# Interleaving the two score passes by half head in the layer 1 attention (TensorE and VectorE step order)

A Trainium2 kernel in raw Bass, reviewed for correctness before it was run.

## The reference

~~~python
import numpy as np
import jax
import jax.numpy as jnp
def _softmax(x, axis=-1):
    return jax.nn.softmax(x, axis=axis)
def _gelu(x):
    return jax.nn.gelu(x, approximate=True)
def _silu(x):
    return jax.nn.silu(x)
def _sigmoid(x):
    return jax.nn.sigmoid(x)
def _layernorm(x, axis=-1, eps=1e-05):
    m = jnp.mean(x, axis=axis, keepdims=True)
    v = jnp.var(x, axis=axis, keepdims=True)
    return (x - m) / jnp.sqrt(v + eps)
def _scatter_add(tgt, idx, src, axis=0):
    return tgt.at[idx].add(src)
def _segment_sum(src, seg, n):
    return jax.ops.segment_sum(src, seg, n)
kernel_name = 'mk_macaron_d2_jaxref_r8_038523'
def setup_inputs(seed: int=0):
    np.random.seed(seed)
    _w = jnp.asarray
    def _L0_attn_setup():
        import jax, jax.numpy as jnp
        import numpy as np
        HEADS = 16
        key = jax.random.key(seed)
        k1, k2, k3 = jax.random.split(key, 3)
        b, n, c = (4, 512, 128)
        x = jax.random.normal(k1, (b, n, c), dtype=jnp.float32)
        qkv_w = jax.random.normal(k2, (c, c), dtype=jnp.float32) * c ** (-0.5)
        temp = jnp.ones((HEADS, 1), dtype=jnp.float32)
        out_w = jax.random.normal(k3, (c, c), dtype=jnp.float32) * c ** (-0.5)
        out_b = jnp.zeros((c,), dtype=jnp.float32)
        return {'x': x, 'qkv_w': qkv_w, 'temp': temp, 'out_w': out_w, 'out_b': out_b}
    _L0_attn_in = _L0_attn_setup()
    def _L0_ffn_setup():
        import jax, jax.numpy as jnp
        import numpy as np
        D_MODEL = 128
        D_FF = 512
        N_EXPERTS = 4
        key = jax.random.key(seed)
        ks = jax.random.split(key, 8)
        s_in = 1.0 / np.sqrt(D_MODEL)
        s_ff = 1.0 / np.sqrt(D_FF)
        x = jax.random.normal(ks[0], (4, 256, D_MODEL), dtype=jnp.float32)
        W1 = jax.random.uniform(ks[1], (N_EXPERTS, D_MODEL, D_FF), jnp.float32, -s_in, s_in)
        b1 = jax.random.uniform(ks[2], (N_EXPERTS, D_FF), jnp.float32, -s_in, s_in)
        W2 = jax.random.uniform(ks[3], (N_EXPERTS, D_FF, D_MODEL), jnp.float32, -s_ff, s_ff)
        b2 = jax.random.uniform(ks[4], (N_EXPERTS, D_MODEL), jnp.float32, -s_ff, s_ff)
        Wg = jax.random.uniform(ks[5], (D_MODEL, N_EXPERTS), jnp.float32, -s_in, s_in)
        bg = jax.random.uniform(ks[6], (N_EXPERTS,), jnp.float32, -s_in, s_in)
        return {'x': x, 'W1': W1, 'b1': b1, 'W2': W2, 'b2': b2, 'Wg': Wg, 'bg': bg}
    _L0_ffn_in = _L0_ffn_setup()
    def _L1_attn_setup():
        import jax, jax.numpy as jnp
        import numpy as np
        NUM_HEADS = 16
        ROPE_BASE = 10000.0
        ROPE_SCALE = 3.0
        def _rope_tables(L, head_dim, dtype):
            theta = 1.0 / ROPE_BASE ** (jnp.arange(0, head_dim, 2, dtype=jnp.float32) / head_dim) * ROPE_SCALE
            ang = jnp.arange(L, dtype=jnp.float32)[:, None] * theta[None, :]
            return (jnp.cos(ang).astype(dtype), jnp.sin(ang).astype(dtype))
        def _apply_rope(t, cos, sin):
            B, H, L, D = t.shape
            tr = t.reshape(B, H, L, D // 2, 2)
            real, imag = (tr[..., 0], tr[..., 1])
            c = cos[None, None, :, :]
            s = sin[None, None, :, :]
            out_real = real * c - imag * s
            out_imag = real * s + imag * c
            return jnp.stack([out_real, out_imag], axis=-1).reshape(B, H, L, D)
        key = jax.random.key(seed)
        k1, k2, k3 = jax.random.split(key, 3)
        B, L, C = (4, 256, 128)
        std = 1.0 / np.sqrt(C)
        x = jax.random.normal(k1, (B, L, C), dtype=jnp.float32)
        w_qkv = jax.random.normal(k2, (C, 3 * C), dtype=jnp.float32) * std
        w_proj = jax.random.normal(k3, (C, C), dtype=jnp.float32) * std
        b_proj = jnp.zeros((C,), dtype=jnp.float32)
        return {'x': x, 'w_qkv': w_qkv, 'w_proj': w_proj, 'b_proj': b_proj}
    _L1_attn_in = _L1_attn_setup()
    def _L1_ffn_setup():
        import jax, jax.numpy as jnp
        import numpy as np
        DMODEL = 128
        N_EXPERTS = 32
        EXPERT_SIZE = 64
        N_HEADS = 4
        WEIGHT_SCALE = 1.0
        key = jax.random.key(seed)
        k0, k1, k2, k3 = jax.random.split(key, 4)
        x = jax.random.normal(k0, (2, 256, DMODEL), dtype=jnp.float32)
        expert_sel = jax.random.normal(k1, (N_EXPERTS, DMODEL), dtype=jnp.float32) * DMODEL ** (-0.5)
        keys = jax.random.normal(k2, (N_EXPERTS, DMODEL, EXPERT_SIZE), dtype=jnp.float32) * DMODEL ** (-0.5)
        values = jax.random.normal(k3, (N_EXPERTS, EXPERT_SIZE, DMODEL), dtype=jnp.float32) * (N_EXPERTS * EXPERT_SIZE) ** (-0.5)
        return {'x': x, 'expert_sel': expert_sel, 'keys': keys, 'values': values}
    _L1_ffn_in = _L1_ffn_setup()
    _d = {'L0_attn_x': _L0_attn_in['x'], 'L0_attn_qkv_w': _L0_attn_in['qkv_w'], 'L0_attn_temp': _L0_attn_in['temp'], 'L0_attn_out_w': _L0_attn_in['out_w'], 'L0_attn_out_b': _L0_attn_in['out_b'], 'L0_ffn_W1': _L0_ffn_in['W1'], 'L0_ffn_b1': _L0_ffn_in['b1'], 'L0_ffn_W2': _L0_ffn_in['W2'], 'L0_ffn_b2': _L0_ffn_in['b2'], 'L0_ffn_Wg': _L0_ffn_in['Wg'], 'L0_ffn_bg': _L0_ffn_in['bg'], 'L1_attn_w_qkv': _L1_attn_in['w_qkv'], 'L1_attn_w_proj': _L1_attn_in['w_proj'], 'L1_attn_b_proj': _L1_attn_in['b_proj'], 'L1_ffn_expert_sel': _L1_ffn_in['expert_sel'], 'L1_ffn_keys': _L1_ffn_in['keys'], 'L1_ffn_values': _L1_ffn_in['values']}
    _x0 = _d['L0_attn_x']
    _d['L0_attn_x'] = jax.random.normal(jax.random.fold_in(jax.random.key(seed), 1), (16, 512, 128), dtype=_x0.dtype)
    del _x0
    return _d
def reference(L0_attn_x, L0_attn_qkv_w, L0_attn_temp, L0_attn_out_w, L0_attn_out_b, L0_ffn_W1, L0_ffn_b1, L0_ffn_W2, L0_ffn_b2, L0_ffn_Wg, L0_ffn_bg, L1_attn_w_qkv, L1_attn_w_proj, L1_attn_b_proj, L1_ffn_expert_sel, L1_ffn_keys, L1_ffn_values):
    def _L0_attn_ref(x, qkv_w, temp, out_w, out_b):
        import jax, jax.numpy as jnp
        import numpy as np
        HEADS = 16
        b, n, c = x.shape
        h = HEADS
        d = c // h
        w = jnp.einsum('bnc,oc->bno', x, qkv_w).reshape(b, n, h, d).transpose(0, 2, 1, 3)
        norm = jnp.sqrt(jnp.sum(w * w, axis=-2, keepdims=True))
        w_normed = w / jnp.maximum(norm, 1e-12)
        s = jnp.sum(w_normed * w_normed, axis=-1) * temp[None, :, :]
        pi = jax.nn.softmax(s, axis=1)
        pi_norm = pi / (jnp.sum(pi, axis=-1, keepdims=True) + 1e-08)
        dots = jnp.einsum('bhn,bhnd->bhd', pi_norm, w * w)
        attn = 1.0 / (1.0 + dots)
        out = -w * pi[..., None] * attn[:, :, None, :]
        out = out.transpose(0, 2, 1, 3).reshape(b, n, c)
        return jnp.einsum('bnc,oc->bno', out, out_w) + out_b
    def _L0_ffn_ref(x, W1, b1, W2, b2, Wg, bg):
        import jax, jax.numpy as jnp
        import numpy as np
        D_MODEL = 128
        D_FF = 512
        N_EXPERTS = 4
        gate_logits = jnp.einsum('bld,de->ble', x, Wg) + bg
        idx = jnp.argmax(jax.nn.softmax(gate_logits, axis=-1), axis=-1)
        h = jnp.einsum('bld,edf->belf', x, W1) + b1[None, :, None, :]
        h = jax.nn.gelu(h, approximate=False)
        y = jnp.einsum('belf,efd->beld', h, W2) + b2[None, :, None, :]
        onehot = jax.nn.one_hot(idx, N_EXPERTS, dtype=x.dtype)
        out = jnp.einsum('beld,ble->bld', y, onehot)
        return out
    def _L1_attn_ref(x, w_qkv, w_proj, b_proj):
        import jax, jax.numpy as jnp
        import numpy as np
        NUM_HEADS = 16
        ROPE_BASE = 10000.0
        ROPE_SCALE = 3.0
        def _rope_tables(L, head_dim, dtype):
            theta = 1.0 / ROPE_BASE ** (jnp.arange(0, head_dim, 2, dtype=jnp.float32) / head_dim) * ROPE_SCALE
            ang = jnp.arange(L, dtype=jnp.float32)[:, None] * theta[None, :]
            return (jnp.cos(ang).astype(dtype), jnp.sin(ang).astype(dtype))
        def _apply_rope(t, cos, sin):
            B, H, L, D = t.shape
            tr = t.reshape(B, H, L, D // 2, 2)
            real, imag = (tr[..., 0], tr[..., 1])
            c = cos[None, None, :, :]
            s = sin[None, None, :, :]
            out_real = real * c - imag * s
            out_imag = real * s + imag * c
            return jnp.stack([out_real, out_imag], axis=-1).reshape(B, H, L, D)
        B, L, C = x.shape
        H = NUM_HEADS
        D = C // H
        scale = D ** (-0.5)
        qkv = (x @ w_qkv).reshape(B, L, 3, H, D).transpose(2, 0, 3, 1, 4)
        q, k, v = (qkv[0], qkv[1], qkv[2])
        cos, sin = _rope_tables(L, D, x.dtype)
        q = _apply_rope(q, cos, sin)
        k = _apply_rope(k, cos, sin)
        attn = jnp.einsum('bhqd,bhkd->bhqk', q, k) * scale
        attn = jax.nn.softmax(attn, axis=-1)
        out = jnp.einsum('bhqk,bhkd->bhqd', attn, v)
        out = out.transpose(0, 2, 1, 3).reshape(B, L, C)
        return out @ w_proj + b_proj
    def _L1_ffn_ref(x, expert_sel, keys, values):
        import jax, jax.numpy as jnp
        import numpy as np
        DMODEL = 128
        N_EXPERTS = 32
        EXPERT_SIZE = 64
        N_HEADS = 4
        WEIGHT_SCALE = 1.0
        B, S, D = x.shape
        xt = x.reshape(-1, D)
        N = xt.shape[0]
        sel_logits = jnp.einsum('nd,ed->ne', xt, expert_sel)
        gates = jax.nn.sigmoid(sel_logits)
        sel_val, sel_idx = jax.lax.top_k(gates, N_HEADS)
        gate_full = jnp.zeros_like(gates).at[jnp.arange(N)[:, None], sel_idx].set(sel_val)
        scores = jax.nn.relu(jnp.einsum('nd,edf->nef', xt, keys))
        scores = scores * gate_full[:, :, None]
        out = jnp.einsum('nef,efv->nv', scores, values)
        return out.reshape(B, S, -1)
    x = L0_attn_x
    x = x + 0.5 * _L0_ffn_ref(_layernorm(x, axis=-1), L0_ffn_W1, L0_ffn_b1, L0_ffn_W2, L0_ffn_b2, L0_ffn_Wg, L0_ffn_bg)
    x = x + _L0_attn_ref(_layernorm(x, axis=-1), L0_attn_qkv_w, L0_attn_temp, L0_attn_out_w, L0_attn_out_b)
    x = x + 0.5 * _L0_ffn_ref(_layernorm(x, axis=-1), L0_ffn_W1, L0_ffn_b1, L0_ffn_W2, L0_ffn_b2, L0_ffn_Wg, L0_ffn_bg)
    x = x + 0.5 * _L1_ffn_ref(_layernorm(x, axis=-1), L1_ffn_expert_sel, L1_ffn_keys, L1_ffn_values)
    x = x + _L1_attn_ref(_layernorm(x, axis=-1), L1_attn_w_qkv, L1_attn_w_proj, L1_attn_b_proj)
    x = x + 0.5 * _L1_ffn_ref(_layernorm(x, axis=-1), L1_ffn_expert_sel, L1_ffn_keys, L1_ffn_values)
    return x
_drawn_inputs = setup_inputs
def setup_inputs(seed=0):
    import zlib
    import numpy as np
    out = dict(_drawn_inputs(seed))
    spreads = {'L0_attn_temp': (1.0, 0.2), 'L0_attn_out_b': (0.0, 0.1), 'L1_attn_b_proj': (0.0, 0.1)}
    factors = {}
    for name, (base, spread) in spreads.items():
        noise = np.random.default_rng([zlib.crc32(name.encode()), seed]).standard_normal(out[name].shape)
        drawn = base * np.exp(spread * noise) if base else spread * noise
        out[name] = jnp.asarray(drawn.astype(out[name].dtype))
    for name, factor in factors.items():
        out[name] = (out[name] * factor).astype(out[name].dtype)
    return out
~~~

## The kernel before

This version passed the check below.

Parts that the change does not touch are left out, as marked.

~~~python
from contextlib import ExitStack
import numpy as np
import concourse.bass as bass
from concourse import mybir
ALU = mybir.AluOpType
ACT = mybir.ActivationFunctionType
AXX = mybir.AxisListType.X
F32 = mybir.dt.float32
F32R = mybir.dt.float32r
BF16 = mybir.dt.bfloat16
FP16 = mybir.dt.float16
P = 128
D = 128
BATCH, SEQ = 16, 512
BLK = SEQ // P
TILES = BATCH
PAIRS = TILES // 2
HEADS, HD = 16, 8
E0, FF0 = 4, 512
FB0 = FF0 // P
E1, FF1 = 32, 64
FB1 = E1 * FF1 // P
PER1 = P // FF1
TOP1 = 4
LEAD = 3
BIG = 3.0e38
LN_EPS = 1e-5
GROUPS, HPG = 4, 4
VC = 3 * HD + 1
SCALE = HD ** -0.5
POOL_FB = (2, 5, 8, 11, 14)
POOL_KB = 2
AHEAD = 5
EARLY = 3
FIRST = (0, 0, TILES, 0, 0, TILES)
KIND = (0, 1, 0, 3, 4, 3)
HP = 2
def token_constants():
# ... lines 39 to 73 left out
    theta = (np.float32(1.0) / np.float32(10000.0) ** (np.arange(0, HD, 2, dtype=np.float32) / np.float32(HD))
             * np.float32(3.0)).astype(np.float32)
    ang = (np.arange(SEQ, dtype=np.float32)[:, None] * theta[None, :]).astype(np.float32)
    cos, sin = np.cos(ang.astype(np.float64)), np.sin(ang.astype(np.float64))
    col = np.arange(SEQ)
    pos = BLK * (col % P) + col // P
    ch = np.arange(P) % HD
    sign = np.where(ch % 2 == 0, -1.0, 1.0)[:, None]
    c["cos"] = np.ascontiguousarray(cos[pos][:, ch // 2].T.astype(np.float32))
    c["sin"] = np.ascontiguousarray((sin[pos][:, ch // 2].T * sign).astype(np.float32))
    return c
def macaron(nc, x_in, w, const, out):
    whole = ExitStack()
    with whole:
        def sem(name):
            return whole.enter_context(nc.semaphore(name))
        def persistent(name, shape, dt=F32):
            return whole.enter_context(nc.sbuf_tensor(name, shape, dt))
        ps = whole.enter_context(nc.psum_tensor("ps", [P, 8, 512], F32))
# ... lines 93 to 109 left out
        def early_sb(name, shape, dt=F32):
            return early.enter_context(nc.sbuf_tensor(name, shape, dt))
# ... lines 112 to 121 left out
        equal = early_sb("equal", [P, BLK, E0])
        first = early_sb("first", [P, BLK])
        onehot = early_sb("onehot", [P, BLK, 3 * E0], BF16)
        half_hot = [early_sb(f"half_hot{b}", [P, BLK, E0]) for b in range(2)]
# ... lines 126 to 132 left out
        with ExitStack() as once_own:
            bias_f = once_own.enter_context(nc.sbuf_tensor("bias_f", [P, 2, 512], F32))
            bias_p = once_own.enter_context(nc.sbuf_tensor("bias_p", [P, 3, 2, 512], BF16))
            bias_r = once_own.enter_context(nc.sbuf_tensor("bias_r", [P, 2, 2, 512], F32))
        ffn0_own = ExitStack()
        def ffn0_sb(name, shape, dt=F32):
            return ffn0_own.enter_context(nc.sbuf_tensor(name, shape, dt))
# ... lines 140 to 145 left out
        def att0_sb(name, shape, dt=F32):
            return att0_own.enter_context(nc.sbuf_tensor(name, shape, dt))
# ... lines 148 to 164 left out
        def ffn1_memory():
            with ExitStack() as own:
                def sb(name, shape, dt=F32):
                    return own.enter_context(nc.sbuf_tensor(name, shape, dt))
# ... lines 169 to 180 left out
        def late_sb(name, shape, dt=F32):
            return late.enter_context(nc.sbuf_tensor(name, shape, dt))
# ... lines 183 to 197 left out
        with ExitStack() as once_own:
            stage_l = [once_own.enter_context(nc.sbuf_tensor(f"stage_l{b}", [P, 2048], F32)) for b in range(2)]
        prob = late_sb("prob", [P, HP, BLK, SEQ])
        prob_lo = late_sb("prob_lo", [P, HP, BLK, SEQ], FP16)
        v32 = late_sb("v32", [P, BLK, D])
# ... lines 203 to 238 left out
        def over_tiles(eng, ph, head, body):
# ... lines 240 to 244 left out
            body(t0 + TILES - 2, 0, True)
            body(t0 + TILES - 1, 1, False)
        def barrier(eng, n):
            eng.drain().then_inc(phase_end, 1)
            eng.wait_ge(phase_end, 4 * n)
        FFN0_PH, FFN1_PH = (0, 2), (3, 5)
        TR, SM = 0, 1
# ... lines 252 to 254 left out
        WT, SC, PT, PR, YA = 1, 2, 3, 4, 5
        PASS1, PASS2, OB, MISC = 0, 2, 6, 7
        def prob_hi(s):
            return prob[:, s].bitcast(BF16).rearrange("p b (n two) -> p b n two", two=2)[:, :, :, 1]
        def wide(bank, rows=P, dt=F32):
            v = ps[0:rows, bank, :]
# ... lines 261 to 308 left out
        def _(pool):
# ... lines 310 to 315 left out
            def rstd_of(ph):
                def head(t, p):
                    ve = sig(ph, "var_eps")
                    pass_wait(pool, sig(ph, "meanvar"), t + 1)
                    pool.tensor_scalar(var_eps[:], meanvar[:, :, 1], LN_EPS, None, ALU.add).then_inc(ve, 1)
                    pool.wait_ge(ve, t + 1)
                    pool.tensor_tensor(rstd[:], var_eps[:], neg_half[:], ALU.pow).then_inc(sig(ph, "rstd"), 1)
# ... lines 323 to 342 left out
            for ph in (3, 4, 5):
# ... lines 344 to 349 left out
                else:
# ... lines 351 to 355 left out
                    def value_part(t, p, i):
# ... lines 357 to 359 left out
                        if i == 0:
                            vc.tile(t)
# ... lines 362 to 373 left out
                    def step4(t, p, h, more):
                        n, q = t + 1, 1 - p
                        if h == 3 and more:
                            rstd_of(4)(n, q)
                        pool.wait_ge(sig(4, "prob"), t * 2 * HEADS + 2 * h + 2)
                        s, kb = h % HP, slice(BLK - POOL_KB, BLK)
                        pool.tensor_tensor(prob_lo[:, s, kb], prob[:, s, kb], prob_hi(s)[:, kb],
                                           ALU.subtract).then_inc(sig(4, "lo_pool"), 1)
                        if 6 <= h < 11 and more:
# ... lines 383 to 398 left out
        def _(act):
# ... lines 400 to 480 left out
            def attention1():
# ... lines 482 to 500 left out
                def exps(t, h):
                    s = h % HP
                    for half in range(2):
                        act.wait_ge(sig(ph, "st"), t * 2 * HEADS + 2 * h + half + 1)
                        b0 = PASS2 + 2 * half
                        act.activation(prob[:, s, 2 * half:2 * half + 2, :], ps[:, b0:b0 + 2, :], ACT.Exp,
                                       scale=SCALE).then_inc(sig(ph, "prob"), 1)
                def project(t):
                    act.wait_ge(sig(ph, "oT"), t + 1)
                    copy(oT[:], wide(MISC)).then_inc(sig(ph, "oT_sb"), 1)
                def step(t, p, h, more, before=None):
                    n, q = t + 1, 1 - p
                    exps(t, h)
                    if h == 0:
                        key_pads(t, 2)
                    if h == 1:
                        queries(t, 2, q_st[:, 0, :], "qs")
                        if before is not None:
                            project(before)
                    if h == 3:
                        queries(t, 1, q_sh[:, 1, :], "qsh")
# ... lines 522 to 554 left out
                def body(t, p, more):
                    for h in range(EARLY, HEADS):
                        step(t, p, h, more)
                    if more:
                        for h in range(EARLY):
                            step(t + 1, 1 - p, h, True, before=t)
                    else:
                        project(t)
# ... lines 563 to 576 left out
        def _(dve):
# ... lines 578 to 630 left out
            for k in range(2):
                once.step(dve.tensor_scalar(bias_r[:, 0, k], bias_p[:, 0, k], small[:, 3 * k:3 * k + 1], None,
                                            ALU.mult))
                once.settle()
# ... lines 635 to 638 left out
                once.step(dve.scalar_tensor_tensor(out=bias_m[:, k], in0=bias_p[:, 2, k],
                                                   scalar=small[:, 3 * k + 2:3 * k + 3],
                                                   in1=bias_r[:, 1, k], op0=ALU.mult, op1=ALU.add))
            once.step(dve.tensor_scalar(ones3[:], ones3[:], small[:, 11:12], None, ALU.add))
            once.step(dve.tensor_tensor(temp_ind[:], temp_b[:], small[:, 16:16 + HEADS], ALU.mult))
            unstage(0, (flat(sel_expert[:]),))
# ... lines 645 to 652 left out
            def ffn0(ph):
                rc = Chain(dve, sig(ph, "route_steps"), 8)
                ac = Chain(dve, sig(ph, "add_steps"), BLK * E0)
                def route(t, p):
                    rc.tile(t)
# ... lines 658 to 669 left out
                    rc.settle()
                    rc.step(dve.tensor_reduce(first[:], equal[:], AXX, ALU.max))
                    rc.settle()
                    rc.step(dve.tensor_tensor(logit[:], equal[:], first[:].unsqueeze(2).broadcast_to(bc),
                                              ALU.is_equal))
                    rc.settle()
                    rc.step(dve.tensor_scalar(half_hot[p][:], logit[:], 0.5, None, ALU.mult))
                    for k in range(3):
                        last = copy(onehot[:, :, E0 * k:E0 * k + E0], logit[:])
# ... lines 679 to 709 left out
                def body(t, p, more):
                    n, q = t + 1, 1 - p
                    ac.tile(t)
# ... lines 713 to 731 left out
            def ffn1(ph):
                m = ffn1_mem
                rc = Chain(dve, sig(ph, "route_steps"), 11)
                def top(t, p):
                    rc.tile(t)
# ... lines 737 to 796 left out
            def attention0():
# ... lines 798 to 800 left out
                def head(t, p):
# ... lines 802 to 804 left out
                    hc.tile(t)
                    dve.wait_ge(sig(ph, "wsq"), t + 1)
                    hc.step(dve.tensor_scalar(inv2[:], norm2[:], 1e-24, None, ALU.max))
                    hc.settle()
                    hc.step(dve.reciprocal(inv2[:], inv2[:]))
                    hc.settle()
                    hc.step(dve.tensor_scalar(norm_ind[:], temp_ind[:], inv2[:], None, ALU.mult))
                    hc.settle()
                    dve.sem_inc(sig(ph, "norm_ind"), 1)
# ... lines 814 to 829 left out
                def body(t, p, more):
                    bc_.tile(t)
                    dve.wait_ge(sig(ph, "pi_sum"), t + 1)
                    bc_.step(dve.tensor_tensor_reduce(out=prod[:], in0=wsq[p][:], in1=pi_rows[:], scale=1.0,
                                                      scalar=0.0, op0=ALU.mult, op1=ALU.add,
                                                      accum_out=dots[:, 0:1]))
                    bc_.step(dve.tensor_scalar(dots[:, 1:2], pi_sum[:], 1e-8, None, ALU.add))
                    bc_.settle()
                    bc_.step(dve.reciprocal(dots[:, 2:3], dots[:, 1:2]))
                    bc_.settle()
                    bc_.step(dve.tensor_scalar(dots[:, 3:4], dots[:, 0:1], dots[:, 2:3], 1.0,
                                               ALU.mult, ALU.add))
                    bc_.settle()
                    bc_.step(dve.reciprocal(dots[:, 0:1], dots[:, 3:4]))
                    bc_.settle()
                    bc_.step(dve.tensor_scalar(dots[:, 1:2], dots[:, 0:1], -1.0, None, ALU.mult))
                    bc_.settle()
                    dve.scalar_tensor_tensor(out=outT[:], in0=w32[p][:], scalar=dots[:, 1:2], in1=pi_rows[:],
                                             op0=ALU.mult, op1=ALU.mult).then_inc(sig(ph, "outT"), 1)
                    if more:
                        head(t + 1, 1 - p)
                    dve.wait_ge(sig(ph, "y"), t + 1)
                    bc_.step(dve.tensor_tensor(x_tile(ph, t), x_tile(ph, t), rows4(YA), ALU.add))
                    bc_.settle()
                    bc_.step(dve.tensor_tensor(x_tile(ph, t), x_tile(ph, t),
                                               out_b0[:].unsqueeze(1).broadcast_to([P, BLK, D]), ALU.add))
                    bc_.settle()
                    dve.sem_inc(sig(ph, "x_done"), 4)
                over_tiles(dve, ph, head, body)
            def attention1():
                ph = 4
                rp = Chain(dve, sig(ph, "rope_steps"), 6)
                oc = Chain(dve, sig(ph, "o_steps"), 3 * GROUPS)
                xc = Chain(dve, sig(ph, "x_steps"), 2)
                def rotary(t, p, i):
                    if i == 0:
                        rp.tile(t)
                    dve.wait_ge(sig(ph, "qk"), t * 4 + i + 1)
                    dve.tensor_tensor(rope[:, i % 2], wide(MISC), (cos_t, sin_t)[i % 2][:],
                                      ALU.mult).then_inc(sig(ph, "qk_read"), 1)
                    if i % 2:
                        dve.wait_ge(sig(ph, "qk_read"), t * 4 + i + 1)
                        rp.step(dve.tensor_tensor(rope[:, 2], rope[:, 0], rope[:, 1], ALU.add))
                        rp.settle()
                        rp.step(copy(qk_hl[p][:, i // 2, 0], rope[:, 2]))
                        rp.settle()
                        rp.step(sub(qk_hl[p][:, i // 2, 1], rope[:, 2], qk_hl[p][:, i // 2, 0].bitcast(F32)))
                        rp.settle()
                        dve.sem_inc(sig(ph, "qk_hl"), 1)
                def maxima(t, g, j):
                    for b in range(BLK):
                        dve.wait_ge(sig(ph, "s1"), (t * GROUPS + g) * 16 + 4 * j + b + 1)
                        dve.tensor_reduce(qmax[:, g % 2, j, b:b + 1], wide(PASS1 + b % 2), AXX,
                                          ALU.max).then_inc(sig(ph, "qmax"), 1)
                def minus_max(t, g):
                    dve.wait_ge(sig(ph, "qmax"), (t * GROUPS + g + 1) * 16)
                    to = shift[:, g % 2].rearrange("p b (j r) -> p b j r", r=32)[:, :, :, 3 * HD]
                    dve.tensor_scalar(to, qmax[:, g % 2].rearrange("p j b -> p b j"), -1.0, None,
                                      ALU.mult).then_inc(sig(ph, "shift"), 1)
                def low(t, h):
                    dve.wait_ge(sig(ph, "prob"), t * 2 * HEADS + 2 * h + 2)
                    s, kb = h % HP, slice(0, BLK - POOL_KB)
                    sub(prob_lo[:, s, kb], prob[:, s, kb], prob_hi(s)[:, kb]).then_inc(sig(ph, "lo_dve"), 1)
                def output(t, g):
                    if g == 0:
                        oc.tile(t)
                    dve.wait_ge(sig(ph, "pv"), (t * GROUPS + g + 1) * HPG)
                    o = ps[:, OB, 0:HPG * BLK * VC].rearrange("p (n c) -> p n c", c=VC)
                    oc.step(dve.tensor_reduce(o_sum[:], o[:, :, 0:3 * HD].rearrange("p n (k d) -> p n d k", k=3),
                                              AXX, ALU.add))
                    oc.step(dve.reciprocal(o_rcp[:], o[:, :, 3 * HD]))
                    oc.settle()
                    dve.sem_inc(sig(ph, "o_read"), 1)
                    to = o_all[:].rearrange("p b (h d) -> p h b d", d=HD)[:, HPG * g:HPG * g + HPG]
                    src = o_sum[:].rearrange("p (j b) d -> p j b d", j=HPG)
                    rcp = o_rcp[:].rearrange("p (j b) -> p j b", j=HPG)
                    for j in range(HPG):
                        last = dve.tensor_tensor(to[:, j], src[:, j],
                                                 rcp[:, j].unsqueeze(2).broadcast_to([P, BLK, HD]), ALU.mult)
                    oc.step(last)
                    oc.settle()
                    if g == GROUPS - 1:
                        dve.sem_inc(sig(ph, "o_all"), 1)
                def head(t, p):
                    normalise(ph, t, 0)
                    normalise(ph, t, 1)
                    x_low(ph, t, p)
                    for i in range(4):
                        rotary(t, p, i)
                    for h in range(AHEAD):
                        maxima(t, h // HPG, h % HPG)
                        if h == HPG - 1:
                            minus_max(t, 0)
                    for h in range(EARLY):
                        step(t, p, h, True)
                def add_projected(t):
                    xc.tile(t)
                    dve.wait_ge(sig(ph, "y"), t + 1)
                    xc.step(dve.tensor_tensor(x_tile(ph, t), x_tile(ph, t), rows4(MISC), ALU.add))
                    xc.settle()
                    xc.step(dve.tensor_tensor(x_tile(ph, t), x_tile(ph, t),
                                              out_b1[:].unsqueeze(1).broadcast_to([P, BLK, D]), ALU.add))
                    xc.settle()
                    dve.sem_inc(sig(ph, "x_done"), 4)
                def step(t, p, h, more, before=None):
                    n, q = t + 1, 1 - p
                    if h == 3 and more:
                        normalise(ph, n, 0)
                    if h == 4 and more:
                        normalise(ph, n, 1)
                    if h >= 1:
                        low(t, h - 1)
                    elif before is not None:
                        low(before, HEADS - 1)
                    if h == 6 and more:
                        rotary(n, q, 0)
                    if h == 8 and more:
                        rotary(n, q, 3)
                    ahead = h + AHEAD
                    if ahead < HEADS or more:
                        maxima(t + ahead // HEADS, ahead % HEADS // HPG, ahead % HPG)
                    if h % HPG == 0 and h > 0:
                        output(t, h // HPG - 1)
                    if h == 0 and before is not None:
                        output(before, GROUPS - 1)
                    if h == 2 and before is not None:
                        add_projected(before)
                    if ahead % HPG == HPG - 1 and (ahead < HEADS or more):
                        minus_max(t + ahead // HEADS, ahead % HEADS // HPG)
                    if h == 5 and more:
                        x_low(ph, n, q)
                    if h == 6 and more:
                        rotary(n, q, 1)
                    if h == 7 and more:
                        rotary(n, q, 2)
                def body(t, p, more):
                    for h in range(EARLY, HEADS):
                        step(t, p, h, more)
                    if more:
                        for h in range(EARLY):
                            step(t + 1, 1 - p, h, True, before=t)
                    else:
                        low(t, HEADS - 1)
                        output(t, GROUPS - 1)
                        add_projected(t)
                over_tiles(dve, ph, head, body)
            ffn0(0)
            unstage(3, (flat(sel_gate[:]),))
            unstage(4, (keys_hl[:, 0], keys_hl[:, 1]))
            unstage(5, (flat(vals_hl[:, 0]), flat(vals_hl[:, 1])))
            barrier(dve, 1)
            dve.wait_ge(sig(1, "zeroed"), 1)
            attention0()
            barrier(dve, 2)
            ffn0(2)
            barrier(dve, 3)
            ffn1(3)
            barrier(dve, 4)
            dve.wait_ge(sig(4, "tables"), 16 * 5)
            unstage(6, (flat(stack_sel[:]),))
            qk_stage = stage_l[1][:, 0:4 * P].rearrange("p (a b) -> p a b", a=4)
            dve.wait_ge(w_in, 16 * 8)
            once.step(copy(w_qk[:, :, 0], qk_stage))
            once.settle()
            once.step(sub(w_qk[:, :, 1], qk_stage, w_qk[:, :, 0].bitcast(F32)))
            once.step(copy(ident_r[:], ident[:]))
            once.settle()
            dve.sem_inc(sig(4, "weights"), 1)
# ... lines 998 to 1002 left out
        def _(pe):
            def three(dst, w_hi, w_lo, x_hi, x_lo, start=True, stop=True):
                pe.matmul(dst, w_hi, x_hi, start=start, stop=False)
                pe.matmul(dst, w_hi, x_lo, start=False, stop=False)
                return pe.matmul(dst, w_lo, x_hi, start=False, stop=stop)
            def transpose_in(ph, t, bank):
                pe.wait_ge(sig(ph, "xn"), t + 1)
# ... lines 1010 to 1018 left out
            def ffn0(ph):
# ... lines 1020 to 1032 left out
                def up(t, p, fb):
                    dst = wide(H0 + fb % 2)
                    if fb >= 2:
                        pe.wait_ge(sig(ph, "gelu"), t * FB0 + fb - 1)
                    pe.matmul(dst, bias_m[:, 0, fb * P:fb * P + P], onehotT[p][:], start=True, stop=False)
                    for e in range(E0):
                        if fb == 0:
                            pe.wait_ge(sig(ph, "x_masked"), t * E0 + e + 1)
                        c = slice(fb * P, fb * P + P)
                        last = three(dst, w1_hl[:, 0, e, c], w1_hl[:, 1, e, c], x_masked[p][:, e, 0],
                                     x_masked[p][:, e, 1], start=False, stop=(e == E0 - 1))
                    last.then_inc(sig(ph, "h"), 1)
                def down(t, tb):
# ... lines 1046 to 1048 left out
                    if tb == 0:
                        pe.wait_ge(sig(ph, "g_lo"), t * FB0 + 1)
                    pe.matmul(dst, ones3[:], bias_m[:, 1], start=True, stop=False)
                    c = slice(tb * P, tb * P + P)
                    for fb in range(FB0):
                        if tb == 0 and fb > 0:
                            pe.wait_ge(sig(ph, "g_lo"), t * FB0 + fb + 1)
                        pe.matmul(dst, g_hi[:, fb, c], w2_hl[:, 0, fb], start=False, stop=False)
                        pe.matmul(dst, g_hi[:, fb, c], w2_hl[:, 1, fb], start=False, stop=False)
                        last = pe.matmul(dst, g_lo[:, fb, c], w2_hl[:, 0, fb], start=False,
                                         stop=(fb == FB0 - 1))
                    last.then_inc(sig(ph, "y"), 1)
# ... lines 1061 to 1140 left out
                        last = pe.transpose(rows4(TR)[:, b], m["yT"][:, b * P:b * P + P], ident[:])
                    last.then_inc(sig(ph, "y_rows"), 1)
                over_tiles(pe, ph, head, body)
            def attention0():
                ph = 1
                def head(t, p):
                    transpose_in(ph, t, TR)
                    pe.wait_ge(sig(ph, "x_lo"), t + 1)
                    three(wide(WT), qkvT_hl[:, 0], qkvT_hl[:, 1], xnT_hl[p][:, 0], xnT_hl[p][:, 1])\
                        .then_inc(sig(ph, "w"), 1)
                    pe.wait_ge(sig(ph, "norm_ind"), t + 1)
                    for b in range(BLK):
                        last = pe.matmul(ps[:, SC, b * HEADS:b * HEADS + HEADS], wsq[p][:, b * P:b * P + P],
                                         norm_ind[:], start=True, stop=True)
                    last.then_inc(sig(ph, "s"), 1)
                def body(t, p, more):
                    pe.wait_ge(sig(ph, "pi"), t + 1)
                    for b in range(BLK):
                        last = pe.transpose(rows4(PT)[:, b], pi[p][:, b], ident[:])
                    last.then_inc(sig(ph, "piT"), 1)
                    pe.wait_ge(sig(ph, "piT_sb"), t + 1)
                    pe.matmul(wide(PR), head_rows[:], piT[:], start=True, stop=True)\
                      .then_inc(sig(ph, "pi_rows"), 1)
                    if more:
                        head(t + 1, 1 - p)
                    pe.wait_ge(sig(ph, "outT"), t + 1)
                    for b in range(BLK):
                        last = pe.matmul(rows4(YA)[:, b], outT[:, b * P:b * P + P], qkv_f[:, 1],
                                         start=True, stop=True)
                    last.then_inc(sig(ph, "y"), 1)
                over_tiles(pe, ph, head, body)
            def attention1():
                ph = 4
                def queries(t, g, p, name):
                    s = stack_sel[:, g]
                    pe.matmul(wide(MISC), s[:, 0], qk_hl[p][:, 0, 0], start=True, stop=False)
                    last = pe.matmul(wide(MISC), s[:, 1], qk_hl[p][:, 0, 1], start=False, stop=True)
                    if name == "qsh":
                        for b in range(BLK):
                            last = pe.matmul(rows4(MISC)[:, b], shift[:, g % 2, b], ident_r[:], start=False,
                                             stop=True, skip_group_check=True)
                    last.then_inc(sig(ph, name), 1)
                def keys(t, g, p):
                    s = stack_sel[:, g]
                    pe.matmul(wide(MISC), s[:, 2], qk_hl[p][:, 1, 0], start=True, stop=False)
                    pe.matmul(wide(MISC), s[:, 3], qk_hl[p][:, 1, 1], start=False, stop=True)\
                      .then_inc(sig(ph, "ks"), 1)
                def pass1(t, g, j):
                    for b in range(BLK):
                        if 4 * j + b >= 2:
                            pe.wait_ge(sig(ph, "qmax"), (t * GROUPS + g) * 16 + 4 * j + b - 1)
                        pe.matmul(wide(PASS1 + b % 2), q_st[:, g % 2, b * P:b * P + P], k_pad[:, HPG * g + j],
                                  start=True, stop=True).then_inc(sig(ph, "s1"), 1)
                def pass2(t, h, first=False):
                    if h % HPG == 0:
                        pe.wait_ge(sig(ph, "qsh_sb"), t * GROUPS + h // HPG + 1)
                    for b in range(BLK):
                        if b % 2 == 0 and not first:
                            pe.wait_ge(sig(ph, "prob"), t * 2 * HEADS + 2 * h - 1 + b // 2)
                        last = pe.matmul(wide(PASS2 + b), k_pad[:, h, b * P:b * P + P],
                                         q_sh[:, (h // HPG) % 2], start=True, stop=True)
                        if b % 2:
                            last.then_inc(sig(ph, "st"), 1)
                def values(t, h, p):
                    pe.wait_ge(sig(ph, "lo_pool"), t * HEADS + h + 1)
                    pe.wait_ge(sig(ph, "lo_dve"), t * HEADS + h + 1)
                    g, s = h // HPG, h % HP
                    if h % HPG == 0 and g > 0:
                        pe.wait_ge(sig(ph, "o_read"), t * GROUPS + g)
                    if h == 0:
                        pe.wait_ge(sig(ph, "v_parts"), t + 1)
                    hi = prob_hi(s)
                    for qb in range(BLK):
                        o0 = ((h % HPG) * BLK + qb) * VC
                        dst = ps[:, OB, o0:o0 + VC]
                        c = slice(qb * P, qb * P + P)
                        for kb in range(BLK):
                            v = v_parts[p][:, kb, h]
                            pe.matmul(dst, hi[:, kb, c], v, start=(kb == 0), stop=False)
                            last = pe.matmul(dst, prob_lo[:, s, kb, c], v, start=False, stop=(kb == BLK - 1))
                    last.then_inc(sig(ph, "pv"), 1)
                def head_v(t, p):
                    pe.wait_ge(sig(ph, "x_hi"), t + 1)
                    for b in range(BLK):
                        last = pe.matmul(rows4(MISC)[:, b], xnT[:, b * P:b * P + P], w_v[:], start=True,
                                         stop=True)
                    last.then_inc(sig(ph, "v"), 1)
                def head_qk(t, p, i):
                    if i == 0:
                        pe.wait_ge(sig(ph, "x_lo"), t + 1)
                    three(wide(MISC), w_qk[:, i, 0], w_qk[:, i, 1], xnT_hl[p][:, 0], xnT_hl[p][:, 1])\
                        .then_inc(sig(ph, "qk"), 1)
                def bank_read(name, count):
                    pe.wait_ge(sig(ph, name), count)
                def attended(t):
                    pe.wait_ge(sig(ph, "o_all"), t + 1)
                    for b in range(BLK):
                        last = pe.transpose(rows4(MISC)[:, b], o_all[:, b], ident[:])
                    last.then_inc(sig(ph, "oT"), 1)
                def project(t):
                    pe.wait_ge(sig(ph, "oT_sb"), t + 1)
                    for b in range(BLK):
                        last = pe.matmul(rows4(MISC)[:, b], oT[:, b * P:b * P + P], w_o[:], start=True,
                                         stop=True)
                    last.then_inc(sig(ph, "y"), 1)
                def shifted(t, g, p):
                    pe.wait_ge(sig(ph, "shift"), t * GROUPS + g + 1)
                    queries(t, g, p, "qsh")
                def small_work(t, p, h, more, before):
                    n, q, g4 = t + 1, 1 - p, t * GROUPS
                    if h == 0:
# ... lines 1252 to 1274 left out
                        else:
                            bank_read("qs_sb", g4 + 4)
                        shifted(t, 2, p)
                    if h == 8 and more:
                        bank_read("qk_read", n * 4 + 3)
                        head_qk(n, q, 3)
                    if h == 9 and more:
                        pe.wait_ge(sig(ph, "qk_hl"), 2 * n + 2)
                        keys(n, 0, q)
                    if h == 10 and more:
                        bank_read("k_pad", n * GROUPS + 1)
                        queries(n, 0, q, "qs")
                    if h == 11:
                        if more:
                            bank_read("qs_sb", n * GROUPS + 1)
                        else:
                            bank_read("qsh_sb", g4 + 3)
                        shifted(t, 3, p)
                    if h == 12 and more:
                        bank_read("qsh_sb", g4 + 4)
                        keys(n, 1, q)
                    if h == 13 and more:
                        bank_read("k_pad", n * GROUPS + 2)
                        queries(n, 1, q, "qs")
                    if h == 15 and more:
                        bank_read("qs_sb", n * GROUPS + 2)
                        shifted(n, 0, q)
                def late_work(t, p, h, more, before):
                    n, q, g4 = t + 1, 1 - p, t * GROUPS
                    if h == 1 and before is not None:
                        bank_read("qs_sb", g4 + 3)
                        attended(before)
                    if h == 2 and before is not None:
                        project(before)
                    if h == 4 and more:
                        bank_read("k_pad", g4 + 4)
                        transpose_in(ph, n, MISC)
                    if h == 5 and more:
                        bank_read("qs_sb", g4 + 4)
                        head_v(n, q)
                    if h == 6 and more:
                        bank_read("qk_read", n * 4 + 1)
                        head_qk(n, q, 1)
                    if h == 7 and more:
                        bank_read("qsh_sb", g4 + 3)
                        head_qk(n, q, 2)
                def step(t, p, h, more, before=None):
                    pass2(t, h, first=(h == 0 and before is None))
                    small_work(t, p, h, more, before)
                    ahead = h + AHEAD
                    if ahead < HEADS:
                        pass1(t, ahead // HPG, ahead % HPG)
                    elif more:
                        ahead -= HEADS
                        pass1(t + 1, ahead // HPG, ahead % HPG)
                    if h > 0:
                        values(t, h - 1, p)
                    elif before is not None:
                        values(before, HEADS - 1, 1 - p)
                    late_work(t, p, h, more, before)
                def head(t, p):
                    pe.wait_ge(sig(ph, "weights"), 1)
                    transpose_in(ph, t, MISC)
                    head_v(t, p)
                    bank_read("v32", t + 1)
                    head_qk(t, p, 0)
                    for i in range(1, 4):
                        bank_read("qk_read", t * 4 + i)
                        head_qk(t, p, i)
                    pe.wait_ge(sig(ph, "qk_hl"), 2 * t + 2)
                    for g in range(2):
                        if g == 1:
                            bank_read("qs_sb", t * GROUPS + 1)
                        keys(t, g, p)
                        bank_read("k_pad", t * GROUPS + g + 1)
                        queries(t, g, p, "qs")
                    bank_read("qs_sb", t * GROUPS + 2)
                    for h in range(AHEAD):
                        if h == HPG:
                            shifted(t, 0, p)
                        pass1(t, h // HPG, h % HPG)
                    pe.wait_ge(sig(ph, "qsh_sb"), t * GROUPS + 1)
                    for h in range(EARLY):
                        step(t, p, h, True)
                def body(t, p, more):
                    for h in range(EARLY, HEADS):
                        step(t, p, h, more)
                    if more:
                        for h in range(EARLY):
                            step(t + 1, 1 - p, h, True, before=t)
                    else:
                        values(t, HEADS - 1, p)
                        attended(t)
                        project(t)
                over_tiles(pe, ph, head, body)
            pe.wait_ge(consts, 16 * 16)
            pe.wait_ge(setup, 3)
            ffn0(0)
            barrier(pe, 1)
            attention0()
            barrier(pe, 2)
            ffn0(2)
# ... lines 1377 to 1383 left out
def kernel(**inputs):
# ... lines 1385 to 1404 left out
    data.update({f"c_{k}": v for k, v in token_constants().items()})
    nc = _bacc.Bacc("TRN2", target_bir_lowering=False, num_devices=1)
    arrays, d = {}, {}
    for name, v in data.items():
        v = np.ascontiguousarray(v)
        arrays[f"in_{name}"] = v
        d[name] = nc.dram_tensor(f"in_{name}", v.shape, mybir.dt.from_np(v.dtype), kind="ExternalInput").ap()
    out = nc.dram_tensor("out_0", (BATCH, SEQ, D), F32, kind="ExternalOutput").ap()
# ... lines 1413 to 1431 left out
~~~

## The change

The change smooths the layer 1 attention pipeline by cutting each head's work into smaller pieces. TensorE issues first-pass score blocks 0 and 1, half of the second-pass scores, the small per-step work, block 2, the other second-pass half, then block 3, so that it always has a matmul ready while VectorE or ScalarE drains a bank. VectorE takes the row maxima in two halves with the low-part subtraction between them. That subtraction starts once the first half of the exponentials is written, because it reads only key blocks 0 and 1.

~~~diff
--- before.py
+++ after.py
@@ -875,10 +875,10 @@
                         rp.settle()
                         rp.step(sub(qk_hl[p][:, i // 2, 1], rope[:, 2], qk_hl[p][:, i // 2, 0].bitcast(F32)))
                         rp.settle()
                         dve.sem_inc(sig(ph, "qk_hl"), 1)
-                def maxima(t, g, j):
-                    for b in range(BLK):
+                def maxima(t, g, j, blocks=range(BLK)):
+                    for b in blocks:
                         dve.wait_ge(sig(ph, "s1"), (t * GROUPS + g) * 16 + 4 * j + b + 1)
                         dve.tensor_reduce(qmax[:, g % 2, j, b:b + 1], wide(PASS1 + b % 2), AXX,
                                           ALU.max).then_inc(sig(ph, "qmax"), 1)
                 def minus_max(t, g):
@@ -886,9 +886,9 @@
                     to = shift[:, g % 2].rearrange("p b (j r) -> p b j r", r=32)[:, :, :, 3 * HD]
                     dve.tensor_scalar(to, qmax[:, g % 2].rearrange("p j b -> p b j"), -1.0, None,
                                       ALU.mult).then_inc(sig(ph, "shift"), 1)
                 def low(t, h):
-                    dve.wait_ge(sig(ph, "prob"), t * 2 * HEADS + 2 * h + 2)
+                    dve.wait_ge(sig(ph, "prob"), t * 2 * HEADS + 2 * h + 1)
                     s, kb = h % HP, slice(0, BLK - POOL_KB)
                     sub(prob_lo[:, s, kb], prob[:, s, kb], prob_hi(s)[:, kb]).then_inc(sig(ph, "lo_dve"), 1)
                 def output(t, g):
                     if g == 0:
@@ -936,19 +936,21 @@
                     if h == 3 and more:
                         normalise(ph, n, 0)
                     if h == 4 and more:
                         normalise(ph, n, 1)
+                    ahead = h + AHEAD
+                    if ahead < HEADS or more:
+                        maxima(t + ahead // HEADS, ahead % HEADS // HPG, ahead % HPG, (0, 1))
                     if h >= 1:
                         low(t, h - 1)
                     elif before is not None:
                         low(before, HEADS - 1)
                     if h == 6 and more:
                         rotary(n, q, 0)
                     if h == 8 and more:
                         rotary(n, q, 3)
-                    ahead = h + AHEAD
                     if ahead < HEADS or more:
-                        maxima(t + ahead // HEADS, ahead % HEADS // HPG, ahead % HPG)
+                        maxima(t + ahead // HEADS, ahead % HEADS // HPG, ahead % HPG, (2, 3))
                     if h % HPG == 0 and h > 0:
                         output(t, h // HPG - 1)
                     if h == 0 and before is not None:
                         output(before, GROUPS - 1)
@@ -1184,18 +1186,18 @@
                     s = stack_sel[:, g]
                     pe.matmul(wide(MISC), s[:, 2], qk_hl[p][:, 1, 0], start=True, stop=False)
                     pe.matmul(wide(MISC), s[:, 3], qk_hl[p][:, 1, 1], start=False, stop=True)\
                       .then_inc(sig(ph, "ks"), 1)
-                def pass1(t, g, j):
-                    for b in range(BLK):
+                def pass1(t, g, j, blocks=range(BLK)):
+                    for b in blocks:
                         if 4 * j + b >= 2:
                             pe.wait_ge(sig(ph, "qmax"), (t * GROUPS + g) * 16 + 4 * j + b - 1)
                         pe.matmul(wide(PASS1 + b % 2), q_st[:, g % 2, b * P:b * P + P], k_pad[:, HPG * g + j],
                                   start=True, stop=True).then_inc(sig(ph, "s1"), 1)
-                def pass2(t, h, first=False):
-                    if h % HPG == 0:
+                def pass2(t, h, half, first=False):
+                    if h % HPG == 0 and half == 0:
                         pe.wait_ge(sig(ph, "qsh_sb"), t * GROUPS + h // HPG + 1)
-                    for b in range(BLK):
+                    for b in (2 * half, 2 * half + 1):
                         if b % 2 == 0 and not first:
                             pe.wait_ge(sig(ph, "prob"), t * 2 * HEADS + 2 * h - 1 + b // 2)
                         last = pe.matmul(wide(PASS2 + b), k_pad[:, h, b * P:b * P + P],
                                          q_sh[:, (h // HPG) % 2], start=True, stop=True)
@@ -1318,16 +1320,21 @@
                     if h == 7 and more:
                         bank_read("qsh_sb", g4 + 3)
                         head_qk(n, q, 2)
                 def step(t, p, h, more, before=None):
-                    pass2(t, h, first=(h == 0 and before is None))
+                    first = h == 0 and before is None
+                    ahead = h + AHEAD
+                    scores = ahead < HEADS or more
+                    t1, g, j = t + ahead // HEADS, ahead % HEADS // HPG, ahead % HPG
+                    if scores:
+                        pass1(t1, g, j, (0, 1))
+                    pass2(t, h, 0, first)
                     small_work(t, p, h, more, before)
-                    ahead = h + AHEAD
-                    if ahead < HEADS:
-                        pass1(t, ahead // HPG, ahead % HPG)
-                    elif more:
-                        ahead -= HEADS
-                        pass1(t + 1, ahead // HPG, ahead % HPG)
+                    if scores:
+                        pass1(t1, g, j, (2,))
+                    pass2(t, h, 1, first)
+                    if scores:
+                        pass1(t1, g, j, (3,))
                     if h > 0:
                         values(t, h - 1, p)
                     elif before is not None:
                         values(before, HEADS - 1, 1 - p)
~~~

## The check

The check is the build for the chip, then a run in the instruction-level simulator with its race detector on. The run must end, and the outputs must be finite and agree with the reference within bounds. The ways it can end:

A. it passes
B. a data race: two accesses to the same memory (SBUF, PSUM or DRAM) that nothing orders, a PSUM bank conflict among them
C. a semaphore race: a wait that different increments can meet, or an increment or clear that is not ordered with a wait and can change what the wait sees
D. deadlock or hang: instructions wait on each other for ever, whether the build finds the cycle, the simulator stops, or the run times out
E. NaN or inf turns up in an output or on the way
F. wrong values: finite, but they differ from the reference by more than the check allows
G. a read of memory that was never written or still holds another tile's data, or an access out of bounds
H. the build refuses the kernel: no space, an operand or instruction that the hardware rules do not allow, or a check of the builder such as low-precision accumulation
I. the chip stops the program with an error

## The review, before the run

**`low` with the shorter wait.** It reads `prob[:, s, 0:2]`, since `POOL_KB` is 2. `exps` writes that range in half 0, which raises `prob` to 32t+2h+1, exactly the new wait. ScalarE's half 1 writes blocks 2:4, which are disjoint. Safe.

**Reuse of `prob` and `prob_lo` slots.** Head h reuses head h-2's slot. `values(h-2)` is issued in step h-1, before `pass2(h, 0)` raises `st`. `exps(h)` waits on `st`, and `low(h)` waits on `prob`. `values(h-2)` itself waits for `lo_dve` and `lo_pool`. Safe.

**`pass2` by halves.** Half 0 waits for `prob` 2h-1 and half 1 for 2h, the reads of head h-1 from the same banks. `st` still rises twice per head, in order. Safe.

**Deadlock.** Block 2 of `pass1` needs block 0's maximum and block 3 needs block 1's. VectorE takes both before `low` and `rotary`. `rotary(n, q, 3)` needs the `head_qk` of `small_work(8)`, issued before block 2. Half 1 of `pass2` now follows `small_work(h)`, so that function must not wait for ScalarE work placed after `exps(h)`. The visible waits fit results from step h-1 or earlier. No cycle found, though some lines are hidden.

**Semaphores.** `s1`, `qmax`, `st`, `prob` and `lo_dve` each keep one incrementing engine, the same totals and a monotone order.

**PASS1 banks at a group boundary.** This deserves the least trust. `pass1` guards reuse with `if 4 * j + b >= 2`, so blocks 0 and 1 of j=0 wait for nothing. In the old order `small_work` ran first. At the boundary steps it called `shifted`, which waits for `shift`. `minus_max` raises that only after `qmax` reaches the whole group's 16. This protected the unguarded blocks. Now `pass1(t1, g, j, (0, 1))` is first in the step.

Take t=0, step 11, with `more` true: ahead=16, so tile 1, g=0, j=0. PE's last `qmax` wait was block 3 of head 15, at 3·16+12+3-1 = 62. That covers head 15's blocks 0 and 1. Reductions 63 and 64 still read `PASS1` and `PASS1+1`.

Later in step 10 PE runs `values(0, 9)`, which waits for `lo_dve`. VectorE issues that `low` before `maxima(..., (2, 3))`, so it proves nothing about them. `late_work(10)` is empty. The two new matmuls therefore overwrite both banks with no order against the two reads.

The same gap opens first at step 3: PE has waited for `qmax` 30, while reductions 31 and 32 read head 7. Steps 7 and 15 repeat it.

The window may be real. By the Trainium skill's "VectorE: DVE Perf Modes" cost table, a 512-element PSUM read takes roughly (120+512)/0.96 ≈ 660 ns, so two take about 1.3 µs. The Trainium skill's "PSUM — Partial Sum Buffer" says a TensorE write meeting a VectorE read in one bank and quadrant is a collision.

**`q_st` at the same place.** `queries(n, 0, q, "qs")` is issued in `small_work(10)`, and ScalarE then fills `q_st[:, 0]`. The guard `bank_read("qs_sb", n * GROUPS + 1)` sits in `small_work(11)`, now after the first two matmuls that read `q_st`. Step 15 does the same with `bank_read("qs_sb", n * GROUPS + 2)`. On a tile with no successor, the visible `qs_sb` wait for group 3 sits in `small_work(7)`, also after the read.

**Numerics.** First-pass maxima feed only the softmax shift, which cancels as long as exp neither overflows nor underflows. A wrong maximum may leave the output within bounds, so the race detector is the likelier first report.

**Shapes, dtypes and space.** No new tensors or operand forms; the blocks cover 0 to 3 exactly once on both engines.

Chances: A 6%, B 85%, C 2%, D 4%, E 1%, F 1%, G 1%, H 0%, I 0%.

Forecast: B.

## The result

The version failed with a data race.

~~~text
RaceCondition: Single-core race (core 0)
READ(q_st) without proper synchronization with prior op WRITE(q_st) which is Activation instruction #1079, but this READ is only synchronized with Activation instructions through #1078.
Prior Instruction I-1511 : ACT Activation wait:S[qs_4]>=3 out=[dt.float32r@q_st_set:[[1024, 128], [1, 512]]] in=[dt.float32@ps_set+3584:[[4096, 128], [1, 512]], 0, 1, 0] func=ActivationFunctionType.Copy  update:S[qs_sb_4]++1
Current Instruction I-9383 :  PE Matmult out=[dt.float32@ps_set:[[4096, 128], [1, 512]]] in=[dt.float32r@k_pad_set+4096:[[8192, 128], [1, 512]], dt.float32r@q_st_set:[[1024, 128], [1, 128]]] start_tensor_calc=True stop_tensor_calc=True tile_size=(128, 128) tile_position=(0, 0)  update:S[s1_4]++1
~~~

## The repair

A later version passed the same check. Against the failing version:

~~~diff
--- before.py
+++ after.py
@@ -1182,20 +1182,22 @@
                             last = pe.matmul(rows4(MISC)[:, b], shift[:, g % 2, b], ident_r[:], start=False,
                                              stop=True, skip_group_check=True)
                     last.then_inc(sig(ph, name), 1)
                 def keys(t, g, p):
                     s = stack_sel[:, g]
                     pe.matmul(wide(MISC), s[:, 2], qk_hl[p][:, 1, 0], start=True, stop=False)
                     pe.matmul(wide(MISC), s[:, 3], qk_hl[p][:, 1, 1], start=False, stop=True)\
                       .then_inc(sig(ph, "ks"), 1)
                 def pass1(t, g, j, blocks=range(BLK)):
+                    if j == 0 and 0 in blocks:
+                        pe.wait_ge(sig(ph, "qs_sb"), t * GROUPS + g + 1)
                     for b in blocks:
-                        if 4 * j + b >= 2:
+                        if not (isinstance(t, int) and t == g == 0 and 4 * j + b < 2):
                             pe.wait_ge(sig(ph, "qmax"), (t * GROUPS + g) * 16 + 4 * j + b - 1)
                         pe.matmul(wide(PASS1 + b % 2), q_st[:, g % 2, b * P:b * P + P], k_pad[:, HPG * g + j],
                                   start=True, stop=True).then_inc(sig(ph, "s1"), 1)
                 def pass2(t, h, half, first=False):
                     if h % HPG == 0 and half == 0:
                         pe.wait_ge(sig(ph, "qsh_sb"), t * GROUPS + h // HPG + 1)
                     for b in (2 * half, 2 * half + 1):
                         if b % 2 == 0 and not first:
                             pe.wait_ge(sig(ph, "prob"), t * 2 * HEADS + 2 * h - 1 + b // 2)
~~~

## Why

**Which access.** The moving operand of I-9383 is `k_pad_set+4096`. With 512 columns per head that is head 8, so `HPG * g + j` is 8, with g=2 and j=0. `q_st_set` and `ps_set` at offset 0 give `g % 2` = 0, block 0 and bank `PASS1`. This is block 0 of `pass1(t, 2, 0, ...)`, issued at h=3, since `ahead` = 3 + 5 = 8.

The write I-1511 waits for `S[qs_4]>=3`, the third query product (groups 0, 1, 2 of tile 0). It reads PSUM at 3584 = 7·512, which is `MISC`, and writes `q_st` at offset 0. That is ScalarE's `queries(t, 2, q_st[:, 0, :], "qs")` in step 1 of tile 0.

**Why nothing orders them.** The change puts `pass1(t1, g, j, (0, 1))` first in the step. PE's last `prob` wait before it is `pass2(2, 1)`: 2·2-1+1 = 4. `values(t, 1, p)` adds no later one, because Pool's `lo_pool` for head 1 also waits for `prob` 4.

`prob` 4 is raised by half 1 of `exps(t, 1)`. ScalarE's next instruction in that step is the copy into `q_st`. This fits "through #1078" against #1079: PE is ordered one ScalarE instruction short.

The visible wait in `late_work`, `if h == 1 and before is not None: bank_read("qs_sb", g4+3)` in substance, is skipped on tile 0, where `before` is None.

**Why the old order held.** `pass2(t, 3)` came first and waited for `prob` 2·3-1 = 5. ScalarE raises that in `exps(t, 2)`, after the copy. `small_work(3)` also ran before the read; its lines are left out. Both now follow blocks 0 and 1.

**The repair.** This line removes the reported race:

`pe.wait_ge(sig(ph, "qs_sb"), t * GROUPS + g + 1)`

For t=0, g=2 it waits for 3, the value that I-1511 itself raises (`update:S[qs_sb_4]++1`). It also covers the same move at steps 7, 11 and 15. It is a real dependency, so it cures the fault.

The other line replaces `if 4 * j + b >= 2` and closes a second gap that the tool did not report. At the same step 3, PE had waited for `qmax` 16+12+3-1 = 30. Reductions 31 and 32 of head 7 still read banks `PASS1` and `PASS1+1`, which the new matmuls overwrite. Formerly `shifted`, through `shift` and `minus_max`, covered the whole group's 16 maxima. The new condition makes blocks 0 and 1 wait for 31 and 32. It skips only tile 0, group 0, blocks 0 and 1, where there is no earlier maximum.

By the code neither line stands in for the other. `qs_sb` 3 comes from ScalarE and says nothing about VectorE's reductions; `qmax` 31 says nothing about the copy. Each line alone is not run.

**No part in it.** The shorter wait in `low`, the split of `maxima` and the halves of `pass2` remain as they were in the version that passed.

**Not settled.** The run stopped at its first report, so whether the detector would also have named the PSUM banks is not shown. What `small_work(1)` to `small_work(3)` wait for is left out; the message shows only that nothing before the read reaches #1079.

## On a chip

The `q_st` race could matter on a chip: by the message nothing orders PE after the copy, so it could read group 0's old queries, though these scores set only the softmax shift and the copy may well finish in time (not run). The PSUM gap beside it is worse: by the Trainium skill's "PSUM — Partial Sum Buffer", a TensorE write meeting a VectorE read in one bank and quadrant ends the run with an error status and mostly spoils the read.

## The review in hindsight

The forecast was right. The deciding step was asking which waits the old order placed before the first blocks of a group, and finding that `pass1(t1, g, j, (0, 1))` now precedes them. The review named both objects, the `PASS1` banks and `q_st`, and the repair guards both.

Its real flaw is the place. For `q_st` it listed step 11, step 15 and step 7 of a tile with no successor, and ranked the banks first. The tool stopped on `q_st` at step 3 of tile 0, which it did not list.

The entry "**`pass2` by halves.** Half 0 waits for `prob` 2h-1 and half 1 for 2h" treated these waits only as guards of the PASS2 banks. In the old order the same wait, `prob` 5 at h=3, also carried ScalarE's earlier copy into `q_st`.

The visible code could point to this, though the lines of `small_work(1)` and `small_work(2)` are left out. ScalarE's `if h == 1:` fills group 2, and PE's wait for `qs_sb` `g4 + 3` in `late_work` needs `before is not None`, which fails on the first tile. The review had already made the matching argument for the last tile.

## What to carry to other kernels

When work moves earlier in an engine's stream, list every wait it used to follow, including those written for another buffer: in an in-order stream a wait on `prob` had also ordered the read of `q_st`. Then check each operand, inputs and output bank alike, against the waits that still precede it. Do this for the first and last trips separately, where conditional waits are skipped. A guard such as `4 * j + b >= 2` that leaves out the first blocks of every group relies, wherever an earlier group read the same banks, on a wait elsewhere, so it is safer to put the wait beside the access.
